# A change to a kernel

A Trainium2 kernel in raw Bass. Each change is traced through the code before it is run; then its result is given, and at the end why.

## The inputs

From the reference program:

~~~python
kernel_name = 'mk_flamingo_gated_d4_seqx_r8_94ecb7'
~~~

The reference program's inputs, by name, type and shape:

~~~text
x: float32 [64, 128, 128]
ctx_512: float32 [64, 77, 64]
g_xattn: float32 [4]
g_ffn: float32 [4]
L0_xattn_Wq: float32 [128, 128]
L0_xattn_Wkv: float32 [256, 64]
L0_xattn_Wo: float32 [128, 128]
L0_ffn_Wg: float32 [4, 128]
L0_ffn_bg: float32 [4]
L0_ffn_Wi: float32 [512, 128]
L0_ffn_Wo: float32 [128, 512]
L0_ffn_A: float32 [4, 4, 128]
L0_ffn_B: float32 [4, 512, 4]
L1_xattn_Wq: float32 [128, 1024]
L1_xattn_Wk: float32 [64, 1024]
L1_xattn_Wv: float32 [64, 1024]
L1_xattn_Wo: float32 [1024, 128]
L1_xattn_bo: float32 [128]
L1_ffn_Wg: float32 [128, 8]
L1_ffn_W1: float32 [8, 128, 512]
L1_ffn_W3: float32 [8, 128, 512]
L1_ffn_W2: float32 [8, 512, 128]
L2_xattn_Wq: float32 [128, 128]
L2_xattn_bq: float32 [128]
L2_xattn_Wk: float32 [64, 128]
L2_xattn_bk: float32 [128]
L2_xattn_Wv: float32 [64, 128]
L2_xattn_bv: float32 [128]
L2_xattn_Wo: float32 [128, 128]
L2_xattn_bo: float32 [128]
L2_ffn_gate_w: float32 [16, 128]
L2_ffn_w_gate: float32 [16, 128, 64]
L2_ffn_w_up: float32 [16, 128, 64]
L2_ffn_w_down: float32 [16, 64, 128]
L2_ffn_ws_gate: float32 [128, 64]
L2_ffn_ws_up: float32 [128, 64]
L2_ffn_ws_down: float32 [64, 128]
L3_xattn_ln1_g: float32 [128]
L3_xattn_ln1_b: float32 [128]
L3_xattn_ln2_g: float32 [128]
L3_xattn_ln2_b: float32 [128]
L3_xattn_a1_wq: float32 [16, 128, 32]
L3_xattn_a1_wk: float32 [16, 128, 32]
L3_xattn_a1_wv: float32 [16, 128, 32]
L3_xattn_a1_li1_w: float32 [512, 128]
L3_xattn_a1_li1_b: float32 [128]
L3_xattn_a1_lnx_g: float32 [128]
L3_xattn_a1_lnx_b: float32 [128]
L3_xattn_a1_lny_g: float32 [128]
L3_xattn_a1_lny_b: float32 [128]
L3_xattn_a1_ln3_g: float32 [128]
L3_xattn_a1_ln3_b: float32 [128]
L3_xattn_a1_li2_w: float32 [128, 512]
L3_xattn_a1_li2_b: float32 [512]
L3_xattn_a1_li3_w: float32 [512, 128]
L3_xattn_a1_li3_b: float32 [128]
L3_xattn_a2_wq: float32 [16, 128, 32]
L3_xattn_a2_wk: float32 [16, 64, 32]
L3_xattn_a2_wv: float32 [16, 64, 32]
L3_xattn_a2_li1_w: float32 [512, 128]
L3_xattn_a2_li1_b: float32 [128]
L3_xattn_a2_lnx_g: float32 [128]
L3_xattn_a2_lnx_b: float32 [128]
L3_xattn_a2_lny_g: float32 [64]
L3_xattn_a2_lny_b: float32 [64]
L3_xattn_a2_ln3_g: float32 [128]
L3_xattn_a2_ln3_b: float32 [128]
L3_xattn_a2_li2_w: float32 [128, 512]
L3_xattn_a2_li2_b: float32 [512]
L3_xattn_a2_li3_w: float32 [512, 128]
L3_xattn_a2_li3_b: float32 [128]
L3_ffn_cn_w1: float32 [128, 128]
L3_ffn_cn_b1: float32 [128]
L3_ffn_cn_w2: float32 [128, 64]
L3_ffn_cn_b2: float32 [64]
L3_ffn_cn_w3: float32 [64, 32]
L3_ffn_cn_b3: float32 [32]
L3_ffn_cn_w4: float32 [32, 1]
L3_ffn_cn_b4: float32 [1]
L3_ffn_gc_w1: float32 [128, 64]
L3_ffn_gc_b1: float32 [64]
L3_ffn_gc_w2: float32 [64, 32]
L3_ffn_gc_b2: float32 [32]
L3_ffn_gc_w3: float32 [32, 1]
L3_ffn_gc_b3: float32 [1]
L3_ffn_adaptive_range: float32 [1]
~~~

## The kernel

This version passes the check below. Parts that the changes do not touch are left out, as marked.

~~~python
from contextlib import ExitStack
import numpy as np
import concourse.bass as bass
from concourse import mybir
F32 = mybir.dt.float32
F16 = mybir.dt.float16
BF16 = mybir.dt.bfloat16
U32 = mybir.dt.uint32
ALU = mybir.AluOpType
ACT = mybir.ActivationFunctionType
AX = mybir.AxisListType.X
P = 128
# ... lines 13 to 16 left out
BANK = 512
# ... lines 18 to 20 left out
CHUNK = 4
# ... lines 22 to 24 left out
def skewed(eng, n, steps, lead):
    lead = min(lead, n)
    last = max(lag for _, lag in steps)
    assert lead % 2 == 0 and n % 2 == 0 and (n == lead or lead >= last + 2)
    def peeled(ts):
        for t in ts:
            for step, lag in steps:
                if 0 <= t - lag < n:
                    step(It(t - lag, (t - lag) // 2, (t - lag) % 2))
    peeled(range(lead))
    if n > lead:
        with eng.Fori(lead // 2, n // 2) as pair:
            for u in range(2):
                for step, lag in steps:
                    step(It(pair * 2 + (u - lag), pair + (u - lag) // 2, (u - lag) % 2))
    peeled(range(n, n + last))
# ... lines 41 to 46 left out
        steps[name] = (steps[name][0], steps[name][1] + 1)
def in_order(steps, names):
    assert sorted(steps) == sorted(names.split())
    return [steps[name] for name in names.split()]
# ... lines 51 to 57 left out
def nth(it, per=1, c=None, ago=0, back=0):
    value = it.b * per + ((per - 1 if c is None else c) + 1 - back - ago * per)
    return None if isinstance(value, int) and value <= 0 else value
def loads(it, per=1):
    return (it.half + 1) * (16 * per)
class Stage:
# ... lines 64 to 67 left out
    def sb(self, name, shape, dtype=F32):
        return self.ctx.enter_context(self.nc.sbuf_tensor(f"{self.name}_{name}", list(shape), dtype, side=self.side))
    def sb2(self, name, shape, dtype=F32):
        return [self.sb(f"{name}{i}", shape, dtype) for i in range(2)]
    def ps(self, name):
        return self.ctx.enter_context(self.nc.psum_tensor(f"{self.name}_{name}", [P, BANK], F32))
    def ps2(self, name):
        return self.ctx.enter_context(self.nc.psum_tensor(f"{self.name}_{name}", [P, 2 * BANK], F32))
# ... lines 76 to 98 left out
class LnFront:
# ... lines 100 to 137 left out
    def turn(self, pe, it):
        pe.wait_ge(self.s_xn, nth(it))
        if (due := nth(it, ago=1)) is not None:
            pe.wait_ge(self.s_xT, due)
        pe.transpose(self.ps_xT, self.xn[it.par][:, :], self.g.ident[:, :]).then_inc(self.s_turned, 1)
    def fetch(self, act, it, used, per=1):
# ... lines 144 to 147 left out
class Softmax:
    def __init__(self, st, g, banks, heads_of_bank, keys, scale, ps_turn, split=False, direct=False):
# ... lines 150 to 157 left out
        if split:
            self.hiT, self.loT = st.sb2("hiT", [keys, CHUNK * P], F16), st.sb2("loT", [keys, CHUNK * P], F16)
# ... lines 160 to 188 left out
    def exponential_of_bank(self, act, it, c, total=None):
# ... lines 190 to 200 left out
    def turn(self, pe, it, c, ready=None, ready_per=None):
        bank = max(k for k in range(self.nb) if self.first[k] < CHUNK * (c + 1))
        if ready is None:
            pe.wait_ge(self.s_exp, nth(it, self.nb, bank))
        else:
            pe.wait_ge(ready, nth(it, ready_per, c))
        if (due := nth(it, self.nc_, c, back=2)) is not None:
            pe.wait_ge(self.s_rest if self.split else self.s_fetch, due)
        for k in range(CHUNK):
            last = pe.transpose(self.ps_turn[c % 2][0:self.keys, k * P:(k + 1) * P],
                                self.probs[it.par][:, CHUNK * c + k, :], self.g.ident[:, :])
        last.then_inc(self.s_turn, 1)
# ... lines 213 to 238 left out
class GroupFront:
    def __init__(self, st, g, ps_xT, split=True):
# ... lines 241 to 246 left out
        if split:
            self.xhi, self.xlo = st.sb2("xhi", [P, GROUP * P], F16), st.sb2("xlo", [P, GROUP * P], F16)
# ... lines 249 to 254 left out
    def statistics(self, dve, it, free=False):
# ... lines 256 to 283 left out
    def turn(self, pe, it):
        pe.wait_ge(self.s_xn, nth(it))
        if (due := nth(it, ago=1)) is not None:
            pe.wait_ge(self.s_xT, due)
        for j in range(GROUP):
            last = pe.transpose(self.ps_xT[:, j * P:(j + 1) * P], self.xn[it.par][:, j * P:(j + 1) * P], self.g.ident[:, :])
        last.then_inc(self.s_turned, 1)
    def fetch(self, act, it, used, per=1):
# ... lines 292 to 303 left out
    def __init__(self, st, g, experts, front, ps, wg, bias=None):
# ... lines 305 to 309 left out
        self.before = st.sb("before", [P, E, E])
# ... lines 311 to 417 left out
def small_head_attention(nc, g, name, wq, wk, wv, wo, bq=None, bk=None, bv=None, bo=None, gate=0, routed=False):
# ... lines 419 to 428 left out
    with Stage(nc, name, "left") as st:
# ... lines 430 to 438 left out
        wv_a, wv_b = st.sb("wv_a", [P, P], F16), st.sb("wv_b", [P, P], F16)
        bvo_s = st.sb("bvo", [P, P])
        four, none, blank = st.sb("four", [P, 4], F16), st.sb("none", [P, 2, 4]), st.sb("blank", [P, BANK], F16)
        ctx2, ctxT = st.sb2("ctx2", [P, GROUP, KEYS]), st.sb2("ctxT", [P, GROUP, 3, KEYS], F16)
        q_hi, q_lo = st.sb2("q_hi", [P, GROUP * P], F16), st.sb2("q_lo", [P, GROUP * P], F16)
        k_hi, k_lo = st.sb2("k_hi", [P, GROUP, KEYS], F16), st.sb2("k_lo", [P, GROUP, KEYS], F16)
        keys_hi, keys_lo = st.sb2("keys_hi", [P, 4, KEYS], F16), st.sb2("keys_lo", [P, 4, KEYS], F16)
        v_f = st.sb2("v_f", [P, 20, 3, D])
        v_hi, v_lo = [[[st.sb(f"{k}{p}{i}", [P, 20, 3, E1], F16) for i in range(2)] for p in range(2)] for k in ("v_hi", "v_lo")]
        mx, mh, mT = st.sb2("mx", [P, 4, 4]), st.sb2("mh", [P, 4, 32], BF16), st.sb2("mT", [P, P], BF16)
        probs = st.sb2("probs", [P, HEADS * KEYS])
        p_hi = [st.sb(f"p_hi{u}", [P, len(UNITS[u]) * P], F16) for u in range(3)]
        p_lo = [st.sb(f"p_lo{u}", [P, len(UNITS[u]) * P], F16) for u in range(3)]
# ... lines 452 to 455 left out
        fr = GroupFront(st, g, pa, split=False)
# ... lines 457 to 470 left out
        def half(h):
            return scores[h][:, :].rearrange("p (c f) -> p c f", f=BANK)[:, :, 0:W].rearrange("p c (h t) -> p c h t", t=KEYS)
# ... lines 473 to 483 left out
        with nc.Block() as block:
# ... lines 485 to 498 left out
            def _(pool):
# ... lines 500 to 504 left out
                pool.memset(blank[:, :], 0.0).then_inc(s_set, 1)
# ... lines 506 to 604 left out
            def _(pe):
# ... lines 606 to 609 left out
                def turn_x(it):
                    if (due := nth(it, 2, ago=1)) is not None:
                        pe.wait_ge(s_vf, due)
                    fr.turn(pe, it)
# ... lines 614 to 639 left out
                def score(it, j, h):
# ... lines 641 to 644 left out
                    for k, (q, kk) in enumerate(((q_hi, keys_hi), (q_hi, keys_lo), (q_lo, keys_hi))):
                        for c in range(2):
                            rows = slice(64 * h + 32 * c, 64 * h + 32 * c + 32)
                            last = pe.matmul(scores[h][:, c * BANK:c * BANK + W], q[it.par][rows, at(j)],
# ... lines 649 to 654 left out
                def shift(it, j, h):
# ... lines 656 to 658 left out
                    for c in range(2):
                        rows = slice(64 * h + 32 * c, 64 * h + 32 * c + 32)
                        last = pe.matmul(scores[h][:, c * BANK:c * BANK + W], mT[j % 2][rows, :],
# ... lines 662 to 664 left out
                def turn(it, j, u):
                    pe.wait_ge(s_exp, nth(it, 8, 2 * j + (u > 0)))
                    if u == 1:
                        if (due := nth(it, 4, j, back=1)) is not None:
                            pe.wait_ge(s_x, due)
                    else:
                        if (due := nth(it, 12, 3 * j, back=1 if u == 0 else 0)) is not None:
                            pe.wait_ge(s_lo, due)
                    for k, c in enumerate(UNITS[u]):
                        rows = P if c < 9 else PIECE_LAST
                        last = pe.transpose(turned[u % 2][0:rows, at(k)], probs[j % 2][:, c * P:c * P + rows], g.ident[:, :])
                    last.then_inc(s_turn, 1)
                def weigh(it, j, u):
# ... lines 678 to 686 left out
                    for k, c in enumerate(UNITS[u]):
# ... lines 688 to 694 left out
                        if c < 8 and c % 2 == 0:
                            pe.matmul(po[:, HEADS * E1:BANK], blank[:, 0:P], blank[:, HEADS * E1:BANK], start=False, stop=False,
# ... lines 697 to 704 left out
                steps = {"x": lambda it, j: turn_x(it), "q": lambda it, j: queries(it), "k": lambda it, j: keys_of(it),
# ... lines 706 to 710 left out
                for u in range(3):
                    steps[f"turn{u}"] = lambda it, j, u=u: turn(it, j, u)
                    steps[f"weigh{u}"] = lambda it, j, u=u: weigh(it, j, u)
                if routed:
                    lags = {"v1": 2, "x": 1, "q": 1, "k": 1, "v0": 1}
                    order = ["weigh2-2 scoreA shiftB-1 turn0-1 turn_o-2 v1 output-2 scoreB turn1-1 turn2-1 mtA weigh0-1 shiftA mtB weigh1-1",
                             "weigh2-2 scoreA shiftB-1 turn0-1 turn_o-2 x output-2 scoreB turn1-1 turn2-1 q mtA weigh0-1 shiftA mtB weigh1-1",
                             "weigh2-2 scoreA shiftB-1 turn0-1 turn_o-2 k output-2 scoreB turn1-1 turn2-1 mtA weigh0-1 shiftA mtB weigh1-1",
                             "weigh2-2 scoreA shiftB-1 turn0-1 turn_o-2 output-2 scoreB v0 turn1-1 turn2-1 mtA weigh0-1 shiftA mtB weigh1-1"]
                else:
                    lags = {"v1": 2, "x": 1, "q": 1, "k": 1, "v0": 1, "scoreA": 1, "scoreB": 1, "mtA": 1}
                    order = ["turn1-1 turn2-1 shiftA weigh0-1 v1 mtB weigh1-1 weigh2-1 scoreA-3 shiftB x turn_o-1 turn0 output-1 scoreB-3 mtA-3",
                             "turn1-1 turn2-1 q shiftA weigh0-1 mtB weigh1-1 weigh2-1 scoreA-3 shiftB turn_o-1 turn0 output-1 scoreB-3 mtA-3",
                             "turn1-1 k turn2-1 shiftA weigh0-1 mtB weigh1-1 weigh2-1 scoreA-3 shiftB turn_o-1 turn0 output-1 scoreB-3 mtA-3",
                             "turn1-1 turn2-1 shiftA weigh0-1 mtB weigh1-1 weigh2-1 scoreA-3 shiftB v0 turn_o-1 turn0 output-1 scoreB-3 mtA-3"]
# ... lines 726 to 910 left out
def l0_ffn(nc, g, a):
# ... lines 912 to 914 left out
    with Stage(nc, "l0f", "right") as st:
# ... lines 916 to 922 left out
        zeros, s_zeros, s_cleared = st.sb("zeros", [P, 16 * P]), st.sem("s_zeros"), st.sem("s_cleared")
        hi, lo = st.sb("hi", [P, E, F], F16), st.sb("lo", [P, E, F], F16)
# ... lines 925 to 929 left out
        fr = GroupFront(st, g, ps_xT)
# ... lines 931 to 934 left out
        with nc.Block() as block:
            @block.sync
            def _(sp):
# ... lines 938 to 940 left out
                for k in range(blocks):
                    sp.dma_start(g.xs[k * 16 * P:(k + 1) * 16 * P, :].rearrange("(p r) d -> p (r d)", p=P),
                                 zeros[:, :]).then_inc(s_cleared, 16)
                sp.wait_ge(s_cleared, 16 * blocks)
            @block.gpsimd
            def _(pool):
                pool.memset(zeros[:, :], 0.0).then_inc(s_zeros, 1)
# ... lines 948 to 950 left out
            def _(pe):
# ... lines 952 to 963 left out
                def turn(it, j):
                    pe.wait_ge(s_hs, nth(it, GROUP, j))
                    if (due := nth(it, GROUP, j, back=1)) is not None:
                        pe.wait_ge(s_hT, due)
                    for t in range(FT):
                        last = pe.transpose(ps_hT[:, t * P:(t + 1) * P], hs[j % 2][:, t * P:(t + 1) * P], g.ident[:, :])
                    last.then_inc(s_hTp, 1)
# ... lines 971 to 978 left out
                steps = {**numbered("hidden", lambda it, c: hidden(it, c // E, c % E), GROUP * E, 2),
                         **numbered("turn", turn, GROUP, 2), **numbered("down", down, GROUP, 2),
                         "turn_x": (lambda it: fr.turn(pe, it), 1), "score": (lambda it: rt.score(pe, it), 1)}
                later(steps, "turn3 down2 down3")
                skewed(pe, n, in_order(steps, "hidden0 hidden1 hidden2 turn3 hidden3 down2 turn_x hidden4 hidden5 score turn0 "
                                              "hidden6 hidden7 down3 hidden8 hidden9 hidden10 turn1 hidden11 down0 hidden12 "
                                              "hidden13 hidden14 hidden15 turn2 down1"), 6)
            @block.scalar
            def _(act):
# ... lines 988 to 1007 left out
                skewed(act, n, in_order(steps, "relu0 relu1 relu2 relu3 fetch3 fetch_x relu4 relu5 relu6 relu7 fetch0 relu8 relu9 "
                                               "relu10 relu11 fetch1 exp relu12 relu13 relu14 relu15 fetch2"), 6)
            @block.vector
            def _(dve):
# ... lines 1012 to 1053 left out
                steps = in_order(steps, "normalize pair0 pair1 total0 add2 statistics pair2 pair3 total1 remainder add3 logits "
# ... lines 1055 to 1060 left out
def l1_ffn(nc, g, a):
# ... lines 1062 to 1067 left out
    with Stage(nc, "l1f", "right") as st:
# ... lines 1069 to 1072 left out
        split = st.sb("split", [P, E, 2, 2 * F], F16)
        parts, down_w = st.sb2("parts", [P, 2, 2 * F], F16), st.sb2("down", [P, FT * P])
# ... lines 1075 to 1080 left out
def route_tokens(nc, g, a, outer, n, E, F, TILES, wg, w13, w2, split, slots, route, table, s_g, s_w13, s_w2, s_whi, s_wlo):
# ... lines 1082 to 1085 left out
    with Stage(nc, "l1r", "right") as st:
        ps_xT, ps_lg, ps_pos = st.ps("xT"), st.ps("lg"), st.ps("pos")
        fr = GroupFront(st, g, ps_xT, split=False)
        rt = Router(st, g, E, fr, ps_lg, wg)
        tri, ones = st.sb("tri", [P, P], F16), st.sb("ones", [P, P], F16)
        region, steps_of, tile_no = st.sb("region", [P, E]), st.sb("steps", [P, STEPS]), st.sb("tile_no", [P, TILES])
        top, prod = st.sb2("top", [P, GROUP, 2, E]), st.sb("prod", [P, GROUP, 2, E])
        chosen, held = st.sb2("chosen", [P, GROUP, E], F16), st.sb2("held", [P, E], F16)
# ... lines 1094 to 1101 left out
        with nc.Block() as block:
# ... lines 1103 to 1137 left out
            def _(pe):
# ... lines 1139 to 1154 left out
                steps = [(place_of, 2), (lambda it: fr.turn(pe, it), 1), (lambda it: rt.score(pe, it), 1)]
# ... lines 1156 to 1277 left out
def run_experts(nc, g, outer, E, F, TILES, w2, split, parts, down_w, table):
# ... lines 1279 to 1281 left out
    with Stage(nc, "l1e", "right") as st:
        x_in, xhi, xlo = st.sb2("x_in", [P, W]), st.sb2("xhi", [P, W], F16), st.sb2("xlo", [P, W], F16)
# ... lines 1284 to 1291 left out
        with nc.Block() as block:
# ... lines 1293 to 1320 left out
            def _(pe):
                def turn(it):
                    p = it.par
                    pe.wait_ge(s_x[p], loads(it))
                    if (due := nth(it, ago=1)) is not None:
                        pe.wait_ge(s_lo, due)
                    for k in range(W // P):
                        last = pe.transpose(ps_xT[:, k * P:(k + 1) * P], x_in[p][:, k * P:(k + 1) * P], g.ident[:, :])
                    last.then_inc(s_turned, 1)
                def up(it, t):
# ... lines 1331 to 1337 left out
                    for bank, i in ((ps_1[t % 2], 0), (ps_3[t % 2], 1)):
                        f = slice(i * F + t * P, i * F + (t + 1) * P)
                        for k, (w, x) in enumerate(((0, xhi), (0, xlo), (1, xhi))):
                            last = pe.matmul(bank[:, :], parts[p][:, w, f], x[p][:, :], start=(k == 0), stop=(k == 2))
# ... lines 1342 to 1353 left out
                steps = [(lambda it: up(it, 0), 2), (lambda it: up(it, 1), 2), (down, 3), (turn, 1),
# ... lines 1355 to 1394 left out
def l2_ffn(nc, g, a):
# ... lines 1396 to 1400 left out
    with Stage(nc, "l2f", "right") as st:
# ... lines 1402 to 1408 left out
        parts = [[st.sb(f"{k}{i}", [P, E * M + M], F16) for i in ("hi", "lo")] for k in ("gate", "up")]
        s_whi, s_wlo = st.sem("s_whi"), st.sem("s_wlo")
        silu, prod, hid = st.sb2("silu", [P, BANK]), st.sb2("prod", [P, BANK]), st.sb2("hid", [P, BANK])
        hT = st.sb2("hT", [P, BANK])
        ps_xT, ps_lg, ps_hT, ps_y = st.ps("xT"), st.ps("lg"), st.ps("hT"), st.ps("y")
        ps_g, ps_u = [[st.ps(f"{k}{i}") for i in range(2)] for k in "gu"]
        fr = GroupFront(st, g, ps_xT)
# ... lines 1416 to 1419 left out
        def width(c):
            return M if c == 2 else BANK
        with nc.Block() as block:
# ... lines 1423 to 1426 left out
            def _(pool):
# ... lines 1428 to 1441 left out
                skewed(pool, n, in_order(steps, "weigh0 weigh1 deviation weigh2 weigh3 weigh4 weigh5 weigh6 weigh7"), 6)
            @block.tensor
            def _(pe):
# ... lines 1445 to 1448 left out
                def up(it, k):
# ... lines 1450 to 1457 left out
                    for bank, (hi, lo) in ((ps_g[k % 2], parts[0]), (ps_u[k % 2], parts[1])):
                        for i, (x, w) in enumerate(((fr.xhi, hi), (fr.xhi, lo), (fr.xlo, hi))):
                            last = pe.matmul(bank[:, 0:width(c)], x[it.par][:, j * P:(j + 1) * P],
                                             w[:, c * BANK:c * BANK + width(c)], start=(i == 0), stop=(i == 2))
                    last.then_inc(s_up, 1)
                def turn(it, k):
                    j, c = k // CH, k % CH
                    if c == 2:
                        pe.wait_ge(s_prod, nth(it, K, k))
                    else:
                        pe.wait_ge(s_hid, nth(it, 2 * GROUP, 2 * j + c))
                    if (due := nth(it, K, k, back=1)) is not None:
                        pe.wait_ge(s_hT, due)
                    if c == 2:
                        pe.sem_inc(s_pass, 1)
                        last = pe.transpose(ps_hT[0:M, 0:P], prod[k % 2][:, 0:M], g.ident[:, :])
                    else:
                        for t in range(4):
                            last = pe.transpose(ps_hT[:, t * P:(t + 1) * P], hid[k % 2][:, t * P:(t + 1) * P], g.ident[:, :])
                    last.then_inc(s_hTp, 1)
# ... lines 1478 to 1490 left out
                steps = {**numbered("up", up, K, 2), **numbered("turn", turn, K, 2), **numbered("down", down, K, 2),
                         "turn_x": (lambda it: fr.turn(pe, it), 1), "score": (score, 1)}
                later(steps, "turn10 turn11 down9 down10 down11")
                skewed(pe, n, in_order(steps, "up0 turn10 up1 down9 up2 turn11 down10 turn_x down11 turn0 up3 turn1 score up4 down0 "
                                              "up5 turn2 down1 down2 turn3 up6 turn4 down3 up7 turn5 down4 up8 turn6 down5 up9 "
                                              "turn7 up10 down6 turn8 down7 turn9 down8 up11"), 6)
            @block.scalar
            def _(act):
# ... lines 1499 to 1505 left out
                def silu_(it, k):
# ... lines 1507 to 1510 left out
                    act.activation(silu[k % 2][:, 0:w], ps_g[k % 2][:, 0:w], ACT.Silu,
# ... lines 1512 to 1524 left out
                skewed(act, n, in_order(steps, "silu0 fetch10 silu1 fetch11 silu2 fetch0 fetch_x fetch1 silu3 silu4 fetch2 silu5 "
# ... lines 1526 to 1528 left out
            def _(dve):
# ... lines 1530 to 1571 left out
                skewed(dve, n, in_order(steps, "add2 product0 normalize product1 product2 add3 statistics product3 remainder "
                                               "product4 logits add0 product5 product6 compare product7 add1 product8 order "
                                               "product9 product10 select product11 weigh"), 6)
def l1_xattn(nc, g, a):
# ... lines 1576 to 1580 left out
    with Stage(nc, "l1x", "left") as st:
# ... lines 1582 to 1590 left out
        ctx_hi, ctx_lo = st.sb2("ctx_hi", [KEYS, W], F16), st.sb2("ctx_lo", [KEYS, W], F16)
# ... lines 1592 to 1597 left out
        pa, po, py = st.ps("pa"), st.ps("po"), st.ps("py")
# ... lines 1599 to 1607 left out
        with nc.Block() as block:
# ... lines 1609 to 1635 left out
            def _(pe):
# ... lines 1637 to 1650 left out
                def turn(it):
                    if (due := nth(it, 2, ago=1)) is not None:
                        pe.wait_ge(s_qT, due)
                    ln.turn(pe, it)
# ... lines 1655 to 1696 left out
                steps = {**numbered("turn_p", lambda it, c: sm.turn(pe, it, c), 4), **numbered("score", score, 3),
                         **numbered("weigh", weigh, 4), "turn": (turn, 1), **numbered("queries", queries, 2),
                         **numbered("turn_o", turn_o, 2), "output": (output, 4)}
                skewed(pe, g.B, placed(steps, "score1:3 score2:3 weigh1:4 turn_o1:5 turn_p3:4 queries1:2 turn_p0:3 weigh2:4 "
                                              "output:5 turn:1 weigh3:4 score0:2 turn_p1:3 turn_p2:3 queries0:1 weigh0:3 "
                                              "turn_o0:4"), 8)
            @block.scalar
            def _(act):
                for i, (bank, dst) in enumerate([(scores[0], qk[:, 0:BANK]), (scores[1], qk[:, BANK:2 * BANK]),
# ... lines 1706 to 1708 left out
                    act.copy(dst, bank[:, :]).then_inc(s_fused, 1)
# ... lines 1710 to 1795 left out
def l3_attention(nc, g, a, name, pre, first):
# ... lines 1797 to 1802 left out
    with Stage(nc, name, "left") as st:
# ... lines 1804 to 1820 left out
        vhi, vlo = st.sb2("vhi", [T, HEADS * D], F16), st.sb2("vlo", [T, HEADS * D], F16)
# ... lines 1822 to 1842 left out
        with nc.Block() as block:
# ... lines 1844 to 1886 left out
            def _(pe):
                def turn(it):
                    pe.wait_ge(n3.s_hat, nth(it))
                    if (due := nth(it, ago=1)) is not None:
                        pe.wait_ge(s_vlo, due)
                    if not first:
                        pe.wait_ge(ny.s_hat, nth(it))
                    last = pe.transpose(pa[:, 0:P], xh[it.par][:, :], g.ident[:, :])
                    if not first:
                        last = pe.transpose(pa[0:CTX, P:P + KEYS], yh[it.par][:, :], g.ident[0:KEYS, 0:KEYS])
                    last.then_inc(s_turn, 1)
# ... lines 1898 to 1919 left out
                def turn_p(it, c):
                    sm.turn(pe, it, c, s_masked if first else None, 4)
# ... lines 1922 to 1940 left out
                steps = {**numbered("turn_p", turn_p, 4, 5), **numbered("score", score, 4, 4), **numbered("weigh", weigh, 4, 5),
                         "turn": (turn, 3), "queries": (queries, 3), "keys": (keys_of, 3), "values": (values, 3),
                         "turn_o": (turn_o, 6), "output": (output, 6)}
                if first:
                    names = ("score2:3 output:5 queries:2 turn_p2:4 score3:3 keys:2 weigh0:4 weigh1:4 turn_p3:4 values:2 weigh2:4 "
                             "weigh3:4 turn_p0:3 turn_p1:3 turn_o:4 score0:2 turn:1 score1:2")
                else:
                    names = ("values:2 weigh2:4 weigh3:4 turn_p0:3 turn_p1:3 score0:2 turn_o:4 turn:1 score1:2 score2:2 queries:1 "
# ... lines 1949 to 2111 left out
def l3_mlp(nc, g, a, name, pre, first):
# ... lines 2113 to 2116 left out
    with Stage(nc, name, "right") as st:
# ... lines 2118 to 2142 left out
        with nc.Block() as block:
# ... lines 2144 to 2147 left out
            def _(pool):
# ... lines 2149 to 2168 left out
                skewed(pool, n, in_order(steps, names), 6)
            @block.tensor
            def _(pe):
                def turn(it):
                    pe.wait_ge(n3.s_hat, nth(it))
                    if (due := nth(it, ago=1)) is not None:
                        pe.wait_ge(s_yT, due)
                    for j in range(GROUP):
                        last = pe.transpose(ps_t[:, j * P:(j + 1) * P], yh[it.par][:, j * P:(j + 1) * P], g.ident[:, :])
                    last.then_inc(s_turn, 1)
# ... lines 2179 to 2186 left out
                    pe.wait_ge(s_hT, nth(it, FT))
                    if (due := nth(it, ago=2)) is not None:
                        pe.wait_ge(s_sum, due)
                    for t in range(FT):
                        last = pe.matmul(ps_y[it.par][:, j * P:(j + 1) * P], hT[it.par][:, t, j * P:(j + 1) * P], li3[:, t, :],
                                         start=(t == 0), stop=(t == FT - 1))
                    last.then_inc(s_y, 1)
                steps = {"turn": (turn, 1), **numbered("hidden", hidden, FT, 2), **numbered("output", output, GROUP, 3)}
                skewed(pe, n, in_order(steps, "output0 hidden0 hidden1 hidden2 hidden3 output2 output1 turn output3" if first else
                                            "hidden0 output0 hidden1 output1 turn hidden2 output2 hidden3 output3"), 6)
            @block.scalar
            def _(act):
                act.wait_ge(s_w, all_weights)
                def fetch(it):
                    act.wait_ge(s_turn, nth(it))
                    if (due := nth(it, FT, ago=2)) is not None:
                        act.wait_ge(s_h, due)
                    act.activation(yT[it.par][:, :], ps_t[:, :], ACT.Identity, bias=col[:, 1:2], scale=col[:, 0:1]).then_inc(s_yT, 1)
                def gelu(it, t):
                    act.wait_ge(s_h, nth(it, FT, t))
                    if (due := nth(it, GROUP, ago=2)) is not None:
                        act.wait_ge(s_y, due)
                    act.activation(hT[it.par][:, t, :], ps_h[t][:, :], ACT.Gelu, bias=b2[:, t:t + 1]).then_inc(s_hT, 1)
                steps = {"fetch": (fetch, 1), **numbered("gelu", gelu, FT, 2)}
                skewed(act, n, in_order(steps, "gelu0 gelu1 gelu2 gelu3 fetch" if first else "gelu1 gelu0 fetch gelu2 gelu3"), 6)
            @block.vector
            def _(dve):
                def batch(v, it, j):
                    return v[:, bass.ts(it.b * GROUP + j, P)]
                def part(v, it, j):
                    return v[it.par][:, j * P:(j + 1) * P]
                def hat(it):
                    if (due := nth(it, ago=2)) is not None:
                        dve.wait_ge(s_turn, due)
                    n3.hat(dve, it, lambda j: batch(g.y, it, j), lambda j: part(yh, it, j))
                def end_sum(it):
                    c = acc[it.par][:, :]
                    dve.wait_ge(s_a2, nth(it))
                    dve.wait_ge(s_y, nth(it, GROUP))
                    dve.tensor_tensor(c, ps_y[it.par][:, :], c, ALU.add).then_inc(s_sum, 1)
                    dve.wait_ge(s_sum, nth(it))
                    if first:
                        n2.statistics(dve, it, lambda j: part(acc, it, j))
                    else:
                        x = group(g.x, it)
                        dve.scalar_tensor_tensor(x, c, g.gates[:, 3:4], x, ALU.mult, ALU.add).then_inc(s_done, 1)
                steps = {"hat": (hat, 1), "stats": (lambda it: n3.statistics(dve, it, lambda j: batch(g.y, it, j)), 0),
                         "sum": (end_sum, 3)}
                names = "hat stats sum"
                if first:
                    steps["hat2"] = (lambda it: n2.hat(dve, it, lambda j: part(acc, it, j), lambda j: part(acc, it, j)), 4)
                    names = "stats hat hat2 sum"
                skewed(dve, n, in_order(steps, names), 6)
def l3_tokens(nc, g, a):
    return l3_attention(nc, g, a, "l3a", "a1", True)
def l3_tokens_mlp(nc, g, a):
    return l3_mlp(nc, g, a, "l3b", "a1", True)
def l3_context(nc, g, a):
    return l3_attention(nc, g, a, "l3c", "a2", False)
def l3_context_mlp(nc, g, a):
    return l3_mlp(nc, g, a, "l3d", "a2", False)
def l3_ffn(nc, g, a):
    CYC = 3
    Q4 = P // 4
    H2, H3 = P // 2, P // 4
    n = g.B // GROUP
    W = GROUP * P
    with Stage(nc, "l3f", "left") as st:
        w1, w2, w3, w4 = st.sb("w1", [P, P]), st.sb("w2", [P, 2, P]), st.sb("w3", [P, 2, P]), st.sb("w4", [P, GROUP])
        v1, v2, v3 = st.sb("v1", [P, H2]), st.sb("v2", [H2, H3]), st.sb("v3", [H3, 1])
        b1, b2, b3 = st.sb("b1", [P, 1]), st.sb("b2", [P, 1]), st.sb("b3", [P, 1])
        c1, c2 = st.sb("c1", [H2, 1]), st.sb("c2", [H3, 1])
        rows = st.sb("rows", [P, 3])
        s_w = st.sem("s_w")
        weights = [(w1[:, :], a["cn_w1"]), (w2[:, :, :], a["cn_w2"]), (w3[:, :, :], a["cn_w3"]), (w4[:, :], a["cn_w4"]),
                   (b1[:, :], a["cn_b1"]), (b2[:, :], a["cn_b2"]), (b3[:, :], a["cn_b3"]),
                   (v1[:, :], a["gc_w1"]), (v2[:, :], a["gc_w2"]), (v3[:, :], a["gc_w3"]),
                   (c1[:, :], a["gc_b1"]), (c2[:, :], a["gc_b2"]),
                   (rows[:, 0:1], a["cn_b4"].partition_broadcast(P)), (rows[:, 1:2], a["gc_b3"].partition_broadcast(P)),
                   (rows[:, 2:3], a["adaptive_range"].partition_broadcast(P))]
# ... lines 2267 to 2273 stand in the diff
        u = [None] + [st.sb2(f"u{k}_", [P, W]) for k in range(1, CYC)] + [[st.sb("u3", [P, W])] * 2]
        uT = [None] + [st.sb(f"uT{k}", [P, W]) for k in range(1, CYC)]
        h1, h2, h3 = [[st.sb(f"h{m}_{k}", [P, w]) for k in range(CYC)] for m, w in ((1, W), (2, 2 * P), (3, P))]
        th, cp = [st.sb(f"th{k}", [P, GROUP]) for k in range(CYC)], [st.sb(f"cp{k}", [P, GROUP]) for k in range(CYC)]
        tw = [st.sb(f"tw{k}", [P, W]) for k in range(CYC)]
        ps_xT, ps_g = st.ps("xT"), st.ps("g")
        ps_a, ps_b = [[st.ps(f"cycle_{m}{k}") for k in range(CYC)] for m in "ab"]
        fr = GroupFront(st, g, ps_xT, split=False)
        u[0] = fr.xn
        s_const, s_const2 = st.sem("s_const"), st.sem("s_const2")
        s_meanp, s_mean, s_g1p, s_g1, s_g2p, s_g2, s_g3p, s_gth, s_base = [
            st.sem(k) for k in ("s_meanp", "s_mean", "s_g1p", "s_g1", "s_g2p", "s_g2", "s_g3p", "s_gth", "s_base")]
        s_uTp, s_uT, s_h1p, s_h1, s_h2p, s_h2, s_h3p, s_h3, s_zp, s_th, s_cpa, s_cp, s_tw, s_u = [
            [st.sem(f"{k}_{i}") for i in range(CYC)] for k in (
                "s_uTp", "s_uT", "s_h1p", "s_h1", "s_h2p", "s_h2", "s_h3p", "s_h3", "s_zp", "s_th", "s_cpa", "s_cp", "s_tw", "s_u")]
        s_x, s_pass, s_out = st.sem("s_x"), st.sem("s_pass"), st.sem("s_out")
        LAG = [2, 3, 4]
        with nc.Block() as block:
            @block.sync
            def _(sp):
                def store(it):
                    sp.wait_ge(s_x, nth(it))
                    sp.dma_start(g.out[:, bass.ds(it.b * GROUP, GROUP), :].rearrange("p b d -> p (b d)"),
                                 g.x[:, bass.ts(it.b, W)]).then_inc(s_out, 16)
                skewed(sp, n, [(store, 0)], 2)
# ... lines 2299 to 2309 stand in the diff
                        pe.wait_ge(s_gth, due)
                    for j in range(GROUP):
                        last = pe.matmul(ps_g[:, j:j + 1], fr.xn[it.par][:, j * P:(j + 1) * P], mean_of[:, :], start=True, stop=True)
                    last.then_inc(s_meanp, 1)
                def global1(it):
                    if first_of(it):
                        pe.wait_ge(s_w, all_weights)
                    pe.wait_ge(s_mean, nth(it))
                    pe.matmul(ps_g[0:H2, 0:GROUP], v1[:, :], mean[:, :], start=True, stop=True).then_inc(s_g1p, 1)
                def global2(it):
                    pe.wait_ge(s_g1, nth(it))
                    pe.sem_inc(s_pass, 1)
                    pe.matmul(ps_g[0:H3, 0:GROUP], v2[:, :], gh1[:, :], start=True, stop=True).then_inc(s_g2p, 1)
                def global3(it):
                    pe.wait_ge(s_g2, nth(it))
                    pe.matmul(ps_g[:, 0:GROUP], v3[:, :].to_broadcast([H3, P]), gh2[:, :], start=True, stop=True).then_inc(s_g3p, 1)
                def turn(it, k):
                    pe.wait_ge(s_u[k - 1], nth(it))
                    if (due := nth(it, ago=1)) is not None:
                        pe.wait_ge(s_th[k], due)
                    for j in range(GROUP):
                        last = pe.transpose(ps_a[k][:, j * P:(j + 1) * P], u[k][it.par][:, j * P:(j + 1) * P], g.ident[:, :])
                    last.then_inc(s_uTp[k], 1)
                def layer1(it, k):
                    if k == 0:
                        pe.wait_ge(fr.s_xT, nth(it))
                    else:
                        pe.wait_ge(s_uT[k], nth(it))
                    if (due := nth(it, ago=1)) is not None:
                        pe.wait_ge(s_h3[k], due)
                    src = fr.xT[it.par] if k == 0 else uT[k]
                    pe.matmul(ps_b[k][:, :], w1[:, :], src[:, :], start=True, stop=True).then_inc(s_h1p[k], 1)
                def layer2(it, k):
                    if (due := nth(it, ago=1)) is not None:
                        pe.wait_ge(s_th[k], due)
                    pe.wait_ge(s_h1[k], nth(it))
                    out = ps_a[k][:, 0:2 * P].rearrange("p (c t) -> p c t", t=P)
                    tiles = h1[k][:, :].rearrange("p (c s t) -> p c s t", s=2, t=P)
                    for s in range(2):
                        last = pe.matmul(out, w2[:, s, :], tiles[:, :, s, :], start=(s == 0), stop=(s == 1))
                    last.then_inc(s_h2p[k], 1)
                def layer3(it, k):
                    pe.wait_ge(s_h2[k], nth(it))
                    pe.sem_inc(s_pass, 1)
                    for c in range(2):
                        last = pe.matmul(ps_b[k][:, 0:P], w3[:, c, :], h2[k][:, c * P:(c + 1) * P], start=(c == 0), stop=(c == 1))
                    last.then_inc(s_h3p[k], 1)
# ... lines 2357 to 2371 stand in the diff
                    act.wait_ge(s_uTp[k], nth(it))
                    if (due := nth(it, ago=1)) is not None:
                        act.wait_ge(s_h1p[k], due)
                    act.copy(uT[k][:, :], ps_a[k][:, :]).then_inc(s_uT[k], 1)
                def gelu1(it, k):
                    act.wait_ge(s_h1p[k], nth(it))
                    if (due := nth(it, ago=1)) is not None:
                        act.wait_ge(s_h2p[k], due)
                    act.activation(h1[k][:, :], ps_b[k][:, :], ACT.Gelu, bias=b1[:, 0:1]).then_inc(s_h1[k], 1)
                def gelu2(it, k):
                    act.wait_ge(s_h2p[k], nth(it))
                    if (due := nth(it, ago=1)) is not None:
                        act.wait_ge(s_h3p[k], due)
                    act.activation(h2[k][:, :], ps_a[k][:, 0:2 * P], ACT.Gelu, bias=b2[:, 0:1]).then_inc(s_h2[k], 1)
                def gelu3(it, k):
                    act.wait_ge(s_h3p[k], nth(it))
                    if (due := nth(it, ago=1)) is not None:
                        act.wait_ge(s_zp[k], due)
                    act.activation(h3[k][:, :], ps_b[k][:, 0:P], ACT.Gelu, bias=b3[:, 0:1]).then_inc(s_h3[k], 1)
                def tanh(it, k):
                    act.wait_ge(s_zp[k], nth(it))
                    if (due := nth(it, ago=1)) is not None:
                        act.wait_ge(s_cpa[k], due)
                    act.activation(th[k][:, :], ps_a[k][:, 0:GROUP], ACT.Tanh, bias=half[:, 0:1], scale=0.5).then_inc(s_th[k], 1)
                def fetch_mean(it):
                    act.wait_ge(s_meanp, nth(it))
                    act.copy(mean[:, :], ps_g[:, 0:GROUP]).then_inc(s_mean, 1)
                    if first_of(it):
                        act.wait_ge(s_w, all_weights)
                        act.wait_ge(s_const, 1)
                def global1(it):
                    act.wait_ge(s_g1p, nth(it))
                    act.activation(gh1[:, :], ps_g[0:H2, 0:GROUP], ACT.Gelu, bias=c1[:, 0:1]).then_inc(s_g1, 1)
                def global2(it):
                    act.wait_ge(s_g2p, nth(it))
                    act.activation(gh2[:, :], ps_g[0:H3, 0:GROUP], ACT.Gelu, bias=c2[:, 0:1]).then_inc(s_g2, 1)
                def global3(it):
                    act.wait_ge(s_g3p, nth(it))
                    if (due := nth(it, ago=1)) is not None:
                        act.wait_ge(s_base, due)
                    act.activation(gth[:, :], ps_g[:, 0:GROUP], ACT.Tanh, bias=half[:, 1:2], scale=0.5).then_inc(s_gth, 1)
                steps = {"fetch_x": (lambda it: fr.fetch(act, it, s_h1p[0]), 1), "fetch_mean": (fetch_mean, 1),
                         "global1": (global1, 1), "global2": (global2, 1), "global3": (global3, 1)}
                for k in range(CYC):
                    for name, f in (("gelu1", gelu1), ("gelu2", gelu2), ("gelu3", gelu3), ("tanh", tanh)):
                        steps[f"{name}_{k}"] = (lambda it, k=k, f=f: f(it, k), LAG[k])
                    if k:
                        steps[f"fetch{k}"] = (lambda it, k=k: fetch(it, k), LAG[k])
                skewed(act, n, in_order(steps, "fetch1 fetch2 gelu1_0 fetch_x gelu1_2 gelu1_1 gelu2_0 fetch_mean gelu2_2 gelu2_1 "
                                               "gelu3_0 global1 gelu3_2 global2 gelu3_1 tanh_0 tanh_1 global3 tanh_2"), 6)
            @block.vector
            def _(dve):
                def constants():
                    dve.wait_ge(s_w, all_weights)
                    dve.tensor_scalar(half[:, :], rows[:, 0:2], 0.5, None, ALU.mult)
                    dve.tensor_scalar(r03[:, 0:1], rows[:, 2:3], 0.3, None, ALU.mult)
                    dve.tensor_scalar(r03[:, 1:2], rows[:, 2:3], 0.7, None, ALU.mult)
                    dve.drain()
                    dve.sem_inc(s_const, 1)
                def coupling_base(it):
                    dve.wait_ge(s_gth, nth(it))
                    dve.tensor_scalar(slot(it), gth[:, :], r03[:, 1:2], 0.1, ALU.mult, ALU.add).then_inc(s_base, 1)
                def slot(it):
                    return base[:, bass.ts(it.b, GROUP)]
                def couple(it, k):
                    dve.wait_ge(s_th[k], nth(it))
                    dve.wait_ge(s_base, nth(it))
                    if (due := nth(it, ago=1)) is not None:
                        dve.wait_ge(s_tw[k], due)
                    dve.scalar_tensor_tensor(cp[k][:, :], th[k][:, :], r03[:, 0:1], slot(it), ALU.mult, ALU.add).then_inc(s_cpa[k], 1)
                    dve.wait_ge(s_cpa[k], nth(it))
                    src = u[k][it.par][:, :].rearrange("p (j d) -> p j d", d=P)
                    t = tw[k][:, :].rearrange("p (j d) -> p j d", d=P)
                    if (due := nth(it, ago=1)) is not None:
                        dve.wait_ge(s_u[k], due)
                    dve.tensor_tensor(t, src, cp[k][:, :].unsqueeze(2).to_broadcast([P, GROUP, P]), ALU.mult).then_inc(s_tw[k], 1)
                    dve.wait_ge(s_tw[k], nth(it))
                    if k < CYC - 1:
                        if (due := nth(it, ago=2)) is not None:
                            dve.wait_ge(s_uTp[k + 1], due)
# ... lines 2452 to 2473 left out
                steps = {**{f"couple{k}": (lambda it, k=k: couple(it, k), LAG[k]) for k in range(CYC)}, "add": (add, LAG[2]),
                         "base": (coupling_base, 1), "normalize": (normalize, 1), "statistics": (lambda it: fr.statistics(dve, it), 0)}
                skewed(dve, n, in_order(steps, "normalize statistics couple0 couple1 couple2 base add"), 6)
# ... lines 2477 to 2483 left out
        def sb(name, shape):
            return ctx.enter_context(nc.sbuf_tensor(name, shape, F32))
# ... lines 2486 to 2550 left out
def lay_out(i):
# ... lines 2552 to 2593 left out
    o["cn_w2"], o["cn_w3"], o["cn_w4"] = np.zeros((P, 2, P), w2.dtype), np.zeros((P, 2, P), w3.dtype), np.zeros((P, 4), w4.dtype)
# ... lines 2595 to 2618 left out
~~~

## The check

Each version is built for the chip and then run in the instruction-level simulator with its race detector on. The run must end, and the outputs must be finite and agree with the reference within bounds. A version can fail by a data race, a semaphore race, a deadlock, NaN or inf, wrong values, a read of memory that it has not written, or a refusal by the build. The simulator fills memory that was never written with NaN and refuses most reads of bytes that still belong to an earlier tile.

## Change 1, to the kernel above

~~~diff
--- before.py
+++ after.py
@@ -2267,7 +2267,7 @@
         all_weights = 16 * len(weights)
         yield [(dst, src, s_w) for dst, src in weights]
         half, r03 = st.sb("half", [P, 2]), st.sb("r03", [P, 2])
-        mean_of = st.sb("mean_of", [P, 1])
+        mean_of, blank = st.sb("mean_of", [P, 1]), st.sb("blank", [P, BANK], F16)
         mean, gh1, gh2 = st.sb("mean", [P, GROUP]), st.sb("gh1", [H2, GROUP]), st.sb("gh2", [H3, GROUP])
         gth = st.sb("gth", [P, GROUP])
         base = st.sb("base", [P, g.B])
@@ -2299,11 +2299,12 @@
                 sp.wait_ge(s_out, 16 * n)
             @block.gpsimd
             def _(pool):
+                pool.memset(blank[:, :], 0.0).then_inc(s_const2, 1)
                 pool.memset(mean_of[:, :], 1.0 / P).then_inc(s_const2, 1)
                 skewed(pool, n, [(lambda it: fr.inverse_deviation(pool, it), 0)], 2)
             @block.tensor
             def _(pe):
-                pe.wait_ge(s_const2, 1)
+                pe.wait_ge(s_const2, 2)
                 def mean_token(it):
                     pe.wait_ge(fr.s_xn, nth(it))
                     if (due := nth(it, ago=1)) is not None:
@@ -2357,15 +2358,18 @@
                 def layer4(it, k):
                     pe.wait_ge(s_h3[k], nth(it))
                     pe.matmul(ps_a[k][:, 0:GROUP], h3[k][:, :], w4[:, :], start=True, stop=True).then_inc(s_zp[k], 1)
-                steps = {"turn_x": (lambda it: fr.turn(pe, it), 1), "mean": (mean_token, 1), "global1": (global1, 1),
+                def zeros(it):
+                    for i in range(2):
+                        pe.matmul(ps_g[:, P:BANK], blank[:, 0:P], blank[:, P:BANK], start=True, stop=True)
+                steps = {"turn_x": (lambda it: fr.turn(pe, it), 1), **{f"zeros{i}": (zeros, 1) for i in range(4)}, "mean": (mean_token, 1), "global1": (global1, 1),
                          "global2": (global2, 1), "global3": (global3, 1)}
                 for k in range(CYC):
                     for name, f in (("layer1", layer1), ("layer2", layer2), ("layer3", layer3), ("layer4", layer4)):
                         steps[f"{name}_{k}"] = (lambda it, k=k, f=f: f(it, k), LAG[k])
                     if k:
                         steps[f"turn{k}"] = (lambda it, k=k: turn(it, k), LAG[k])
-                skewed(pe, n, in_order(steps, "turn1 layer1_0 turn2 layer1_2 layer1_1 mean turn_x layer2_0 layer2_2 layer2_1 "
-                                              "layer3_0 layer3_2 global1 layer3_1 global2 layer4_0 layer4_2 layer4_1 global3"), 6)
+                skewed(pe, n, in_order(steps, "turn1 layer1_0 turn2 layer1_2 layer1_1 zeros0 mean turn_x layer2_0 layer2_2 layer2_1 zeros1 "
+                                              "layer3_0 layer3_2 global1 layer3_1 global2 zeros2 layer4_0 layer4_2 layer4_1 global3 zeros3"), 6)
             @block.scalar
             def _(act):
                 def fetch(it, k):
~~~

### Trace

1. The diff, in order.
   - Allocation: a new SBUF tile `blank`, [128, 512] F16, 1024 bytes per partition, beside `mean_of`.
   - Pool: a new `pool.memset(blank[:, :], 0.0)` incrementing `s_const2`, placed before the `mean_of` memset.
   - PE prologue: `pe.wait_ge(s_const2, 1)` becomes 2.
   - PE steps: a new `zeros(it)` issues two matmuls into `ps_g[:, P:BANK]`, columns 128..511. It is registered as zeros0..zeros3 at lag 1.
   - PE order string: zeros0 before `mean`, zeros1 after `layer2_1`, zeros2 after `global2`, zeros3 after `global3`.

2. Who writes `blank` before its first read? The Pool memset covers all 512 columns. Pool increments `s_const2` once for each memset, 2 in all, and PE waits for 2 before any step. The old threshold of 1 would have admitted PE after the first memset alone, but the hunk raises it. Both increments come from Pool, and the value 2 can only mean that both memsets completed. The printed change adds no other wait on `s_const2`. The tile is constant afterwards, so the operands are sound.

3. Are the new operands legal? The stationary operand is `blank[:, 0:P]`, 128 by 128 F16. The moving operand is `blank[:, P:BANK]`, 128 by 384 F16. The output is 384 F32 columns, bytes 512..2047 of each partition in one 2 KiB bank. Both inputs have 128 contraction rows and the same dtype. The output stays inside a bank, so legality closes.

4. Does the schedule accept the names? `in_order` asserts that sorted dictionary keys equal sorted names. zeros0..zeros3 appear once each in both. `skewed` has lags up to 4 and lead 6, and 6 >= 4 + 2 holds as before. `zeros` takes `it` only, as `step(It(...))` calls it. It waits on nothing and increments nothing, so it adds no cycle and changes no semaphore count. A deadlock from this hunk is closed.

5. Can `start=True` spoil a partial sum in `ps_g`? The Trainium skill's PSUM page says a first matmul clears the written bits of the whole bank over the quadrants written, but not the data. Every other user of `ps_g` (`mean_token`, `global1`, `global2`, `global3`) is a single matmul with `start=True, stop=True`. No accumulation group stays open across a zeros step. Columns 128..511 of `ps_g` are read nowhere in the printed lines, and the data in columns 0..3 are untouched. By data alone the values stay right.

6. Who else touches the bank of `ps_g`? ACT does, through four reads: `act.copy(mean[:, :], ps_g[:, 0:GROUP])`, global1 from `ps_g[0:H2, 0:GROUP]`, global2 from `ps_g[0:H3, 0:GROUP]` and global3 from `ps_g[:, 0:GROUP]`. The columns are disjoint from 128..511, but the bank is the same, and the zeros output covers all 128 partitions, hence every quadrant these reads use. The PSUM page states that a TensorE write and a ScalarE read on one bank and quadrant at once collide even at disjoint columns, and must be guarded by semaphore.

7. zeros3, first trip (it.b = 0). PE runs `global3`, whose matmul does `.then_inc(s_g3p, 1)`, making 1. The next PE instructions are the two matmuls of zeros3. ACT's `global3` does `act.wait_ge(s_g3p, nth(it))`, that is 1, then reads `ps_g[:, 0:GROUP]`. Is there a wait on PE between global3 and zeros3 for that read, namely on `s_gth`? The only printed PE wait on `s_gth` is in `mean_token`, with `ago=1`, and it runs after zeros3. Nothing orders the two. The ACT read becomes runnable exactly when zeros3 is next on PE.

8. zeros2, same trip. PE `global2` increments `s_g2p` to 1, and zeros2 follows at once. ACT `global2` waits for 1 and reads `ps_g[0:H3, 0:GROUP]`. PE next waits for `s_g2` in `global3`, which stands after zeros2 and three layer4 steps. Again there is no order between the read and zeros2.

9. zeros1. PE has issued `mean` (`s_meanp` = 1), turn_x, and the layer2 steps due, then zeros1. ACT's `fetch_mean` waits on `s_meanp` and stands after gelu1_1 and gelu2_0. In a middle trip `layer2_1` waits `s_h1[1]`, set by gelu1_1, which precedes `fetch_mean` on ACT. That does not cover `fetch_mean`. PE's wait on `s_mean` is in `global1`, after zeros1. This pair is open as well. Later waits cannot order it backwards.

10. zeros0. After the previous global3 come zeros3 and then the next trip's turn and layer1 steps, then zeros0, and only then the `s_gth` wait inside `mean`. For it.b = 1 the read by ACT global3 of trip 0 may still be pending when zeros0 is issued. The turn and layer1 waits name `s_u`, `s_th`, `s_xT`, `s_uT` and `s_h3`. Whether one of them covers ACT global3 through queue order is not needed, since step 7 already leaves a pair open.

11. Could the passing order already have allowed such an overlap on this bank? Before the change, each PE write to `ps_g` waited for the ACT read of the previous value: `mean` on `s_gth`, global1 on `s_mean`, global2 on `s_g1`, global3 on `s_g2`. The bank was handed over strictly. The zeros steps are the only writes that skip that handover.

12. Last trip, b = n - 1: the same pair in zeros3 and ACT global3 recurs with `s_g3p` = n, with no later mean to wait at all. The conflict exists on every trip.

13. Weighing: initialisation, legality, schedule names, semaphore counts and data values all close. The unguarded TensorE writes into the bank that ACT reads do not, at zeros1, zeros2 and zeros3. zeros2 and zeros3 stand directly behind the matmul that releases the ACT read, so an overlap is likely in time as well as unordered. The remaining doubt is whether the detector judges by bank or by bytes. The forecast is a PSUM bank conflict reported as a data race.

Verdict before the run: it fails with a data race (chance of passing: 14 in 100).

### Result

The version failed with a data race.

~~~text
PsumBankConflict: PSUM bank conflict (core 0): Activation READ(l3f_g) and the earlier PE WRITE(l3f_g) both use PSUM bank 1, partitions 0-31, and nothing orders them: the earlier instruction is PE instruction #34850 and engine Activation is only synchronized with PE instructions through #34848.
Prior Instruction I-38638 :  PE Matmult out=[dt.float32@l3f_g_set+128:[[512, 128], [1, 384]]] in=[dt.float16@l3f_blank_set+128:[[512, 128], [1, 384]], dt.float16@l3f_blank_set:[[512, 128], [1, 128]]] start_tensor_calc=True stop_tensor_calc=True tile_size=(128, 128) tile_position=(0, 0) 
Current Instruction I-39264 : ACT TensorCopy wait:S[l3f_s_meanp]>=1 out=[dt.float32@l3f_mean_set:[[4, 128], [1, 4]]] in=[dt.float32@l3f_g_set:[[512, 128], [1, 4]]]  update:S[l3f_s_mean]++1
  F
~~~

## Trying a fix

Step 9 names it: `fetch_mean`, waiting `l3f_s_meanp`>=1, reads `l3f_g` unordered with zeros1's write #34850; Activation knows PE only through #34848. Steps 7 and 8 leave zeros3 and zeros2 alike. PE must await `s_mean`, `s_g2` and `s_gth` there; zeros0 inherits zeros3's wait.

~~~diff
--- before.py
+++ after.py
@@ -2359,8 +2359,12 @@
                     pe.wait_ge(s_h3[k], nth(it))
                     pe.matmul(ps_a[k][:, 0:GROUP], h3[k][:, :], w4[:, :], start=True, stop=True).then_inc(s_zp[k], 1)
-                def zeros(it):
+                def zeros(it, read=None):
+                    if read is not None:
+                        pe.wait_ge(read, nth(it))
                     for i in range(2):
                         pe.matmul(ps_g[:, P:BANK], blank[:, 0:P], blank[:, P:BANK], start=True, stop=True)
-                steps = {"turn_x": (lambda it: fr.turn(pe, it), 1), **{f"zeros{i}": (zeros, 1) for i in range(4)}, "mean": (mean_token, 1), "global1": (global1, 1),
+                reads = (None, s_mean, s_g2, s_gth)
+                steps = {"turn_x": (lambda it: fr.turn(pe, it), 1), "mean": (mean_token, 1), "global1": (global1, 1),
+                         **{f"zeros{i}": (lambda it, s=s: zeros(it, s), 1) for i, s in enumerate(reads)},
                          "global2": (global2, 1), "global3": (global3, 1)}
                 for k in range(CYC):
~~~

Each zeros step now follows the ACT read of the last value in `ps_g`, and the next read waits for a later PE matmul, so the bank is handed over strictly. The new risk is a deadlock: the ACT steps before `fetch_mean`, `global2` and `global3` need only PE work issued before zeros1, zeros2 and zeros3, or work of earlier trips. Semaphore counts and space are unchanged. A pass is likely; left-out waits are the remaining doubt. Chance of passing: 90 in 100.

The patched version passed the check.

The pass bears out step 9 and agrees with steps 7 and 8: PE waits for each ACT read before zeros1 to zeros3. It cures the fault and keeps all eight matmuls per trip. Given up is overlap: PE steps after zeros1, zeros2 and zeros3 now wait for that read too. The sentence on the ACT steps leaves out that on the first trip `fetch_mean` also waits for `s_w` and `s_const`, ahead of ACT's `global2` and `global3`. The printed `constants` waits only for `s_w`; the lines that call it, and the body of `fr.fetch`, are left out, so that no deadlock arises there rests on the run. No run tested one wait alone, zeros0's inherited order included, and the patched version was not run on a chip.

## Why change 1 failed

The Trainium skill's PSUM page gives the deciding rule: two engines on one bank and quadrant must be ordered, even at disjoint columns. It reports `PSUM_COLLISION` and wrong read data on trn2, so on the chip an overlapping copy can read wrong data. Before the change, PE waited for ACT's previous read before each step that overwrote a value in `ps_g`.

The trace in hindsight. Step 6 supplied the rule, and step 9 found the pair that the message shows. Steps 7 and 8 found the same kind of fault, and the patched version adds a wait for each.

Step 11 holds: on the first trip `nth(it, ago=1)` gives None and `mean` has no `s_gth` wait, but no earlier read exists then. Step 5 is false in one item: `mean_token` is not a single matmul but one matmul for each of the GROUP columns; each has `start=True, stop=True`, so no group stays open and the step's conclusion stands.

The result settles step 13's doubt: the detector judges by bank. Step 10 left zeros0 open, and no run shows it failing; in the patched version the `s_gth` wait in the previous trip's zeros3 stands before it in PE's order.

To carry over. When matmuls are added to a PSUM bank that another engine reads or writes, check that each is ordered, before or after, against every such access in the same bank and quadrant, even at disjoint columns. A PE wait placed after the added matmul does not put a read that was already released before it.
